# A change to a kernel

A Trainium2 kernel in raw Bass. Each change is traced through the code before it is run; then its result is given, and at the end why.

## The inputs

From the reference program:

~~~python
kernel_name = 'mk_seq_preln_d2_jaxref_r8_3d6d4e'
~~~

The reference program's inputs, by name, type and shape:

~~~text
L0_attn_x: float32 [1, 2048, 128]
L0_attn_w_qkv: float32 [384, 128]
L0_attn_w_proj: float32 [128, 128]
L0_attn_q_norm_w: float32 [8]
L0_attn_k_norm_w: float32 [8]
L0_ffn_w_freq_real: float32 [128, 128]
L0_ffn_w_freq_imag: float32 [128, 128]
L0_ffn_bias: float32 [128]
L1_attn_Wq: float32 [128, 128]
L1_attn_bq: float32 [128]
L1_attn_Wk: float32 [128, 128]
L1_attn_bk: float32 [128]
L1_attn_Wv: float32 [128, 128]
L1_attn_bv: float32 [128]
L1_attn_Wo: float32 [128, 128]
L1_attn_bo: float32 [128]
L1_attn_stdp: float32 [16]
L1_ffn_Wq: float32 [128, 2560]
L1_ffn_Wkv: float32 [128, 5120]
L1_ffn_Ws: float32 [128, 40]
L1_ffn_Wd: float32 [128, 40]
L1_ffn_Wo: float32 [64, 640]
~~~

## The kernel

This version passes the check below. Parts that the changes do not touch are left out, as marked.

~~~python
from contextlib import ExitStack
import numpy as np
import concourse.bass as bass
from concourse import mybir
F32 = mybir.dt.float32
F32R = mybir.dt.float32r
BF16 = mybir.dt.bfloat16
ALU = mybir.AluOpType
ACT = mybir.ActivationFunctionType
AX = mybir.AxisListType
P = 128
T = 2048
NT = T // P
D = 128
CH = 512
NC = T // CH
TPC = CH // P
H0, D0 = 16, 8
GH = 4
NG = H0 // GH
H1, E1, D1 = 8, 5, 64
TOP = 3
LN_EPS = 1e-5
RMS_EPS = 1e-6
NEG = -1e30
NP0, NP1 = 6, 5
NS = 2
M1 = NT // 2
U1 = NC * M1
ACC = 6
RING = (4, 5, 7)
MAX0 = (-1.5, 6.0, 21.0, 44.0)
PROJ1 = (2.05, 20.5)
STAGE1 = (2.2, 3.0, 3.7)
SHARE = 704
MAX1 = 2.0
def preparation0():
    out, late = [], None
    for g in range(NG):
        out += [(("stagek", g), 3), (("k", g, 0), 1), (("k", g, 1), 1)]
        if late:
            out.append((late, 1))
        out += [(("stageq", g), 3), (("q", g, 0), 1)]
        if g == 0:
            out += [(("rest", 0), 1), (("rest", 1), 1)]
        late = None
        for c in range(NC):
            if c + 1 < NC:
                out.append((("q", g, c + 1), 1))
            if c + 2 < NC:
                out.append((("k", g, c + 2), 1))
            items = []
            for i in range(TPC):
                for b in range(c + 1):
                    n = min(GH, TPC // (i + 1)) if b == c else 1
                    items += [(("max", g, c, i, b, h, n), 1) for h in range(0, GH, n)]
            if late:
                items.insert(5, (late, 1))
            out += items + [(("m", g, c), 0.5)]
            late = ("q2", g, c)
    return out + [(late, 1)]
def preparation1():
    out = []
    for h in range(H1):
        u = U1 * h
        out.append((u - U1 - 4, ("w", h)))
        start, step = u - U1 + PROJ1[0], (PROJ1[1] - PROJ1[0]) / NT
# ... lines 68 to 75 left out
        for c in range(NC):
            end = u + M1 * c - MAX1
            start = end - M1 if c > 1 else u - MAX1 + 0.4 if c else u - U1 + PROJ1[1] + STAGE1[2] + 0.9
            items = [("max", h, TPC * c + i, b) for i in range(TPC) for b in range(NC)]
            out += [(start + (end - start) * k / len(items), item) for k, item in enumerate(items)]
            out += [(end, ("m", h, c)), (end + 1, ("q2", h, c))]
    return sorted(out, key=lambda p: p[0])
def paced(preparation, units):
    places = {("q2", 0, c): MAX0[c] for c in range(NC)}
    places |= {("q2", g, NC - 1): units * g + MAX0[-1] for g in range(1, NG)}
    at, knots, costs = 0.0, [(0.0, -30.0)], []
    for step, cost in preparation:
        if step in places:
            knots.append((at, places[step]))
        costs.append(at)
        at += cost
    return [(float(np.interp(a, *zip(*knots))), step) for a, (step, _) in zip(costs, preparation)]
def merge(preparation, units, foreground):
    seq, i = [], 0
    for u in range(2 * units):
        while i < len(preparation) and preparation[i][0] < u / 2:
            seq.append(preparation[i][1])
            i += 1
        seq += foreground(u // 2, u % 2)
    assert i == len(preparation)
    return seq
class Ring:
    def __init__(self, seq, by_dve, by_act):
        self.turn, self.read, self.by_act, self.order = {}, {}, by_act, []
        counts = {True: 0, False: 0}
        for step in seq:
            if step[0] in by_dve + by_act:
                a = step[0] in by_act
                counts[a] += 1
                self.turn[step], self.read[step] = len(self.order), counts[a]
                self.order.append(step)
    def bank(self, step):
        return RING[self.turn[step] % len(RING)]
def build(nc, A):
    ctx = ExitStack()
    with ctx:
        def sem(name):
            return ctx.enter_context(nc.semaphore(name))
        def sbuf(stack, name, shape, dt=F32):
            return stack.enter_context(nc.sbuf_tensor(name, shape, dt))
        ps = ctx.enter_context(nc.psum_tensor("ps", [P, 8, CH], F32))
        x = sbuf(ctx, "x", [P, NT, D])
        ident = sbuf(ctx, "ident", [P, P])
        eps = sbuf(ctx, "eps", [P, 2])
        stats = sbuf(ctx, "stats", [P, NT, 6])
        meanvar = sbuf(ctx, "meanvar", [P, NT, 2])
        std = sbuf(ctx, "std", [P, NT])
        rstd = sbuf(ctx, "rstd", [P, NT])
        oT = sbuf(ctx, "oT", [P, 2, CH])
        fold = sbuf(ctx, "fold", [P, D1])
        ones = sbuf(ctx, "ones", [P, 1])
        wgate = sbuf(ctx, "wgate", [P, 2, H1 * E1])
        wout = sbuf(ctx, "wout", [P, 3, D])
        wlin = sbuf(ctx, "wlin", [P, 4, D])
        blin = sbuf(ctx, "blin", [P, 3, D])
        bqcol = sbuf(ctx, "bqcol", [P, 1])
        stdp = sbuf(ctx, "stdp", [P, 3, H0])
        blockm = sbuf(ctx, "blockm", [P, D])
        bd = sbuf(ctx, "bd", [P, 2, D])
        bsum = sbuf(ctx, "bsum", [P, H0])
        lden = sbuf(ctx, "lden", [P, 2, TPC, H0])
        l0 = ExitStack()
        s0 = lambda name, shape, dt=F32: sbuf(l0, name, shape, dt)
        identb = s0("identb", [P, P], BF16)
        masksb = s0("masksb", [P, 2, P], BF16)
        wqkv = s0("wqkv", [P, 3 * D])
        wproj = s0("wproj", [P, D])
# ... lines 148 to 155 left out
        stageq = s0("stageq", [P, NT, GH, 32])
        stagek = s0("stagek", [P, NT, GH, 32])
        stagev = s0("stagev", [P, 2, NT, GH, 32])
        qT = s0("qT", [P, 2, T], F32R)
        early = ExitStack()
# ... lines 161 to 174 left out
        linear.close()
        qkv = s0("qkv", [P, NT, 3 * D])
        linear = ExitStack()
        qfT = sbuf(linear, "qfT", [P, T])
# ... lines 179 to 214 left out
        on = s1("on", [P, TPC, D1])
# ... lines 216 to 221 left out
        sq1 = s1("sq1", [P, TPC, P])
        sq2 = s1("sq2", [P, TPC, P])
        k1T = s1("k1T", [P, 2, T], F32R)
        k2T = s1("k2T", [P, 2, T], F32R)
        q1T = s1("q1T", [P, 2, T], F32R)
        q2T = s1("q2T", [P, 2, T], F32R)
        l1.close()
        s_load = sem("s_load")
        s_load1 = sem("s_load1")
        s_w = sem("s_w")
        s_out = sem("s_out")
        s_const = sem("s_const")
        s_pconst = sem("s_pconst")
        s_dve = sem("s_dve")
        s_pool = sem("s_pool")
        s_act = sem("s_act")
        s_mv = sem("s_mv")
        s_std = sem("s_std")
        s_xn = sem("s_xn")
        s_tp = sem("s_tp")
        s_xnT = sem("s_xnT")
        s_qkv = sem("s_qkv")
        s_qkvev = sem("s_qkvev")
        s_ms = sem("s_ms")
        s_rms = sem("s_rms")
        s_roped = sem("s_roped")
        s_stagek = sem("s_stagek")
        s_stageq = sem("s_stageq")
        s_stagev = sem("s_stagev")
        s_turn0 = sem("s_turn0")
        s_read0d = sem("s_read0d")
        s_read0a = sem("s_read0a")
        s_turn1 = sem("s_turn1")
        s_read1d = sem("s_read1d")
        s_read1a = sem("s_read1a")
        s_m = sem("s_m")
        s_sc = sem("s_sc")
        s_exp = sem("s_exp")
        s_av = sem("s_av")
        s_oT = sem("s_oT")
        s_pj = sem("s_pj")
# ... lines 263 to 292 left out
        STEPS0 = [(c, jt) for c in range(NC) for jt in range(TPC * (c + 1))]
        N0 = len(STEPS0)
        LAST0 = [TPC * (c + 1) * (c + 2) // 2 for c in range(NC)]
        def foreground0(u, half):
            if half == 0:
                return [("S", u)] if u < 2 * N0 * NG else []
            seq = []
            k = u // 2 - 2
# ... lines 301 to 308 left out
        def foreground1(u, half):
            if half == 0:
                return [("S", u)] if u < U1 * H1 else []
            seq = []
            if 0 <= u - 2 < U1 * H1:
                seq += [("V", u - 2), ("D", u - 2)]
                if (u - 1) % M1 == 0:
                    seq.append(("O", (u - 1) // M1 - 1))
            if 0 <= u - 4 < U1 * H1 and (u - 3) % M1 == 0:
                seq.append(("F", (u - 3) // M1 - 1))
            return seq
# ... lines 320 to 334 left out
        SEQ0 = merge(by_place(paced(preparation0(), 2 * N0) + after0), 2 * N0 * NG + 36, foreground0)
        NORM = {step: i for i, step in enumerate(
# ... lines 337 to 342 left out
        def wait_read(eng, ring, step):
            a, d = (s_read0a, s_read0d) if ring is ring0 else (s_read1a, s_read1d)
            eng.wait_ge(a if step[0] in ring.by_act else d, ring.read[step])
        def wait_turn(eng, ring, step):
            eng.wait_ge(s_turn0 if ring is ring0 else s_turn1, ring.turn[step] + 1)
        def diag(c, jt):
            return max(0, P * (jt - TPC * c))
        def wait_experts(eng, m):
            if m < NT and m % 2:
                eng.wait_ge(s_gaddv, (m + 1) // 2)
            else:
                eng.wait_ge(s_gadd, m // 2 + 1 if m < NT else m - NT // 2 + 1)
        PAIRS = {r: slice((r - 1) * (2 * E1 - r) // 2, r * (2 * E1 - r - 1) // 2) for r in range(1, E1)}
# ... lines 356 to 368 left out
        first, rest = slice(0, GH), slice(GH, H0)
        def heads(i, hs):
            n = hs.stop - hs.start
            hh = slice(H0 * i + hs.start, H0 * i + hs.stop)
            a = qkv[:, :, 0:2 * D].rearrange("p n (h d) -> p n h d", d=D0)[:, :, hh, :]
            w = normw[:, i, :].unsqueeze(1).unsqueeze(1).to_broadcast([P, NT, n, D0])
            cos, sin = (rope[:, :, r, :].unsqueeze(2).to_broadcast([P, NT, n, D0 // 2]) for r in range(2))
            return a, ms[:, :, hh], tmp[:, :, hh, :], w, cos, sin
        def norm_and_rotate(eng, order_after, hs):
            half = D0 // 2
            parts = [heads(i, hs) for i in range(2)]
            for a, m, t, w, cos, sin in parts:
                ins = eng.tensor_tensor(a, a, m.unsqueeze(3).to_broadcast(list(a.shape)), ALU.mult)
            order_after(ins)
            for a, m, t, w, cos, sin in parts:
                ins = eng.tensor_tensor(a, a, w, ALU.mult)
            order_after(ins)
            for a, m, t, w, cos, sin in parts:
                eng.tensor_tensor(t[:, :, :, 0:half], a[:, :, :, 0:half], sin, ALU.mult)
                ins = eng.tensor_tensor(t[:, :, :, half:D0], a[:, :, :, half:D0], sin, ALU.mult)
            order_after(ins)
            for a, m, t, w, cos, sin in parts:
                eng.tensor_tensor(a[:, :, :, 0:half], a[:, :, :, 0:half], cos, ALU.mult)
                ins = eng.tensor_tensor(a[:, :, :, half:D0], a[:, :, :, half:D0], cos, ALU.mult)
            order_after(ins)
            for a, m, t, w, cos, sin in parts:
                eng.tensor_tensor(a[:, :, :, 0:half], a[:, :, :, 0:half], t[:, :, :, half:D0], ALU.subtract)
                ins = eng.tensor_tensor(a[:, :, :, half:D0], a[:, :, :, half:D0], t[:, :, :, 0:half], ALU.add)
            return ins
        block = ctx.enter_context(nc.Block())
        @block.sync
        def _(sp):
            sp.dma_start(x[:], A["x"].rearrange("(n p) d -> p n d", p=P)).then_inc(s_load, 16)
            sp.dma_start(ident[:], A["ident"]).then_inc(s_load, 16)
            sp.dma_start(wqkv[:], A["wqkvT"]).then_inc(s_load, 16)
            sp.dma_start(normw[:, 0, :], A["qnw"].partition_broadcast(P)).then_inc(s_load, 16)
            sp.dma_start(normw[:, 1, :], A["knw"].partition_broadcast(P)).then_inc(s_load, 16)
            sp.dma_start(rope[:], A["rope"].rearrange("(n p) a f -> p n a f", p=P)).then_inc(s_load, 16)
            sp.dma_start(masks[:], A["masks"].rearrange("a p q -> p a q")).then_inc(s_load, 16)
            sp.dma_start(wproj[:], A["wprojT"]).then_inc(s_load, 16)
            sp.dma_start(dft[:], A["dft"].rearrange("a p q -> p a q")).then_inc(s_load, 16)
            sp.dma_start(wfreq[:, 0, :], A["wre"]).then_inc(s_load, 16)
            sp.dma_start(wfreq[:, 1, :], A["wim"]).then_inc(s_load, 16)
            sp.dma_start(bias0[:], A["bias0"].partition_broadcast(P)).then_inc(s_load, 16)
            for i, name in enumerate(["lWq", "lWk", "lWv", "lWo"]):
                sp.dma_start(wlin[:, i, :], A[name]).then_inc(s_load1, 16)
            for i, name in enumerate(["lbk", "lbv", "lbo"]):
                sp.dma_start(blin[:, i, :], A[name].partition_broadcast(P)).then_inc(s_load1, 16)
            sp.dma_start(bqcol[:], A["lbq"].rearrange("(p a) -> p a", a=1)).then_inc(s_load1, 16)
            sp.dma_start(stdp[:, 0, :], A["stdp"].partition_broadcast(P)).then_inc(s_load1, 16)
            sp.dma_start(blockm[:], A["blockm"]).then_inc(s_load1, 16)
            sp.dma_start(wgate[:, 0, :], A["Ws"]).then_inc(s_load1, 16)
            sp.dma_start(wgate[:, 1, :], A["Wd"]).then_inc(s_load1, 16)
            for i in range(3):
                r = min(P, E1 * D1 - P * i)
                sp.dma_start(wout[0:r, i, :], A["Wo"][P * i:P * i + r, :]).then_inc(s_load1, 16)
            sp.dma_start(fold[:], A["fold"]).then_inc(s_load1, 16)
            sp.wait_ge(s_res, NC)
            for h in range(H1):
                if h:
                    sp.wait_ge(s_wh, h)
                c0 = h * E1 * D1
                sp.dma_start(wraw[:, 0, :], A["Wq"][:, c0:c0 + E1 * D1]).then_inc(s_w, 16)
                for i in range(2):
                    c1 = i * H1 * E1 * D1 + c0
                    sp.dma_start(wraw[:, 1 + i, :], A["Wkv"][:, c1:c1 + E1 * D1]).then_inc(s_w, 16)
            out_v = A["out"].rearrange("(n p) d -> p n d", p=P)
            for c in range(NC):
                wait_read(sp, ring1, ("y", TPC * (c + 1) - 1))
                sp.dma_start(out_v[:, TPC * c:TPC * (c + 1), :], x[:, TPC * c:TPC * (c + 1), :]).then_inc(s_out, 16)
            sp.wait_ge(s_out, 16 * NC)
        @block.tensor
        def _(pe):
            def transpose_tiles(src, ready, count):
                for c in range(NC):
                    pe.wait_ge(ready, count(c))
                    for i in range(TPC):
                        n = TPC * c + i
                        mm = pe.transpose(ps[:, c, P * i:P * (i + 1)], src[:, n, :], ident[:])
                    mm.then_inc(s_tp, 1)
# ... lines 449 to 466 left out
            def take(ring, step):
                turn = ring.turn[step]
                if turn >= len(RING):
                    wait_read(pe, ring, ring.order[turn - len(RING)])
                return ring.bank(step)
            def chunk_transposes(ring, step, src, rows=P):
                b = take(ring, step)
                for i in range(TPC):
                    mm = pe.transpose(ps[0:rows, b, P * i:P * (i + 1)], src(i), ident[:])
                return mm
            for step in SEQ0:
# ... lines 478 to 520 left out
                elif kind == "V":
                    k = step[1]
                    g, (c, jt) = k // N0, STEPS0[k % N0]
                    off = diag(c, jt)
                    pe.wait_ge(s_stagev, g + 1)
                    pe.wait_ge(s_exp, 2 * k + 2)
                    if jt == 0 and g * NC + c:
                        pe.wait_ge(s_oT, g * NC + c)
                    for h in range(GH):
                        u = 2 * k + h // 2
                        mm = pe.matmul(ps[32 * h:32 * h + 32, ACC, off:CH], stagev[:, g % 2, jt, h, :],
                                       pbuf0[:, u % NP0, h % 2, off:CH], start=jt == 0, stop=jt == TPC * (c + 1) - 1,
                                       tile_position=(0, 32 * h))
                    mm.then_inc(s_av, 1)
                elif kind == "F":
                    _, g, c = step
# ... lines 537 to 540 left out
                elif kind in ("at", "lt", "lt2"):
                    c = step[1]
                    if kind == "at":
                        wait_read(pe, ring0, ("F", NG - 1, c))
                    else:
                        pe.wait_ge(s_xn, NC + NORM["sd" if kind == "lt" else "sd2", c] + 1)
                    chunk_transposes(ring0, step, lambda i: xn[:, TPC * c + i, :]).then_inc(s_turn0, 1)
                elif kind == "lin":
# ... lines 549 to 576 left out
            def numerators(c):
                if c >= 1:
                    pe.wait_ge(s_lden, c)
                for i in range(TPC):
                    n = TPC * c + i
                    pe.matmul(ps[:, c, P * i:P * (i + 1)], qfT[:, P * n:P * (n + 1)], bd[:, 0, :],
                              start=True, stop=True)
                    mm = pe.matmul(ps[:, 5, H0 * i:H0 * (i + 1)], qfT[:, P * n:P * (n + 1)], bsum[:],
                                   start=True, stop=True)
                mm.then_inc(s_lin, 1)
# ... lines 587 to 599 left out
            def transposes3(c):
                pe.wait_ge(s_xn, NC + NORM["sd3", c] + 1)
                for i in range(TPC):
                    mm = pe.transpose(ps[:, c, P * i:P * (i + 1)], xn[:, TPC * c + i, :], ident[:])
                mm.then_inc(s_tp, 1)
            def logits(c):
                pe.wait_ge(s_xnT, NC + c + 1)
                for i in range(TPC):
                    n = TPC * c + i
                    mm = pe.matmul(ps[:, 4 + c, 80 * i:80 * (i + 1)], xnT[:, P * n:P * (n + 1)],
                                   wgate[:, :, :].rearrange("p a f -> p (a f)"), start=True, stop=True)
                mm.then_inc(s_g1, 1)
# ... lines 612 to 624 left out
            for step in SEQ1:
# ... lines 626 to 650 left out
                elif kind == "S":
# ... lines 652 to 656 left out
                    for i in range(2):
                        b = 2 * (u % NS) + i
                        t = slice(P * (2 * m + i), P * (2 * m + i + 1))
                        q = slice(CH * c, CH * (c + 1))
                        pe.matmul(ps[:, b, :], k1T[:, h % 2, t], q1T[:, h % 2, q], start=True, stop=False)
                        mm = pe.matmul(ps[:, b, :], k2T[0:D1 + 1, h % 2, t], q2T[0:D1 + 1, h % 2, q],
# ... lines 663 to 675 left out
                elif kind == "F":
# ... lines 677 to 680 left out
                    for i in range(TPC):
                        t = slice(P * i, P * (i + 1))
                        pe.matmul(ps[:, bank, D1 * i:D1 * (i + 1)], oT[:, m % 2, t], fold[:],
                                  start=i == 0, stop=True, skip_group_check=True)
                    for i in range(TPC):
                        t = slice(P * i, P * (i + 1))
                        o = ps[:, bank, TPC * D1 + i:TPC * D1 + i + 1]
                        mm = pe.matmul(o, den[:, m % 2, 0, t], ones[:], start=False, stop=True, skip_group_check=True)
# ... lines 689 to 692 left out
                    pe.wait_ge(s_z, 2 * (NC * (H1 - 1) + n // TPC + 1))
                    for i in range(3):
                        r = min(P, E1 * D1 - P * i)
                        mm = pe.transpose(ps[0:r, bank, P * i:P * (i + 1)],
                                          z[:, n, :, :].rearrange("p e d -> p (e d)")[:, P * i:P * i + r], ident[:])
                    mm.then_inc(s_turn1, 1)
                elif kind == "y":
                    n = step[1]
                    bank = take(ring1, step)
                    wait_read(pe, ring1, ("zt", n))
                    for i in range(3):
                        r = min(P, E1 * D1 - P * i)
                        mm = pe.matmul(ps[:, bank, 0:D], zT[0:r, n % 2, i, :], wout[0:r, i, :],
                                       start=i == 0, stop=i == 2)
                    mm.then_inc(s_turn1, 1)
        @block.scalar
        def _(act):
            msg = ms[:].rearrange("p n (a h) -> p n a h", a=2)
            def deviation(tiles, count):
                act.wait_ge(s_mv, count)
                nc.scalar.activation(std[:, tiles], meanvar[:, tiles, 1], ACT.Sqrt, bias=eps[:, 0:1]).then_inc(s_std, 1)
            deviation(slice(0, NT), 1)
            for c in range(NC):
                act.wait_ge(s_tp, c + 1)
                nc.scalar.activation(xnT[:, CH * c:CH * (c + 1)], ps[:, c, :], ACT.Copy).then_inc(s_xnT, 1)
            for n in range(NT):
                act.wait_ge(s_qkv, n + 1)
                nc.scalar.activation(qkv[:, n, :], ps[:, 4 + n % 4, 0:3 * D], ACT.Copy).then_inc(s_qkvev, 1)
            act.wait_ge(s_ms, 1)
            nc.scalar.activation(msg[:, :, :, 0:GH], msg[:, :, :, 0:GH], ACT.Sqrt, bias=eps[:, 1:2],
                                 scale=1.0 / D0).then_inc(s_rms, 1)
            act.wait_ge(s_mixw, 1)
            nc.scalar.activation(ab[:], ps[:, 0:2, 0:P], ACT.Copy).then_inc(s_mixc, 1)
            act.wait_ge(s_mixw, 2)
            nc.scalar.activation(mix[:], ps[:, 2, 0:P], ACT.Copy, scale=1.0 / D).then_inc(s_mixc, 1)
            act.wait_ge(s_load1, 16 * 16)
            nc.scalar.activation(stdp[:, 1, :], stdp[:, 0, :], ACT.Exp, scale=-1.0).then_inc(s_lina, 1)
            act.wait_ge(s_pconst, 1)
            for step in SEQ0:
                kind = step[0]
                if kind in ("k", "q", "q2"):
                    _, g, c = step
                    wait_turn(act, ring0, step)
                    if g >= 2:
                        act.wait_ge(s_sc, 2 * N0 * (g - 1))
                    b = ring0.bank(step)
                    if kind == "k":
                        if g == 1:
                            act.wait_ge(s_pconst, 2)
                        for h in range(GH):
                            rows = slice(32 * h, 32 * h + 32)
                            ins = nc.scalar.activation(kM[g % 2][rows, h, CH * c:CH * (c + 1)], ps[rows, b, :],
                                                       ACT.Copy)
# ... lines 746 to 749 left out
                elif kind == "S":
                    u = step[1]
                    off = diag(*STEPS0[u // 2 % N0])
                    act.wait_ge(s_sc, u + 1)
                    if u >= NP0:
                        act.wait_ge(s_av, (u - NP0) // 2 + 1)
                    b = 2 * (u % NS)
                    nc.scalar.activation(pbuf0[:, u % NP0, :, off:CH], ps[:, b:b + 2, off:CH], ACT.Exp,
                                         scale=float(D0) ** -0.5).then_inc(s_exp, 1)
                elif kind == "O":
                    _, g, c = step
                    m = g * NC + c
                    act.wait_ge(s_av, N0 * g + LAST0[c])
                    if m >= 2:
                        wait_turn(act, ring0, ("F", (m - 2) // NC, (m - 2) % NC))
                    nc.scalar.activation(oT[:, m % 2, :], ps[:, ACC, :], ACT.Copy).then_inc(s_oT, 1)
                elif step == ("rest", 0):
                    act.wait_ge(s_ms, 2)
                    nc.scalar.activation(msg[:, :, :, GH:], msg[:, :, :, GH:], ACT.Sqrt, bias=eps[:, 1:2],
                                         scale=1.0 / D0).then_inc(s_rms, 1)
                elif kind in ("at", "lt", "lt2"):
                    c = step[1]
                    wait_turn(act, ring0, step)
                    nc.scalar.activation(xnT[:, CH * c:CH * (c + 1)], ps[:, ring0.bank(step), :],
                                         ACT.Copy).then_inc(s_read0a, 1)
                elif kind in ("sd", "sd2"):
                    deviation(slice(TPC * step[1], TPC * (step[1] + 1)), 2 + NORM[step])
                elif kind == "ex":
                    i = step[1]
                    if i % 3 == 0:
                        wait_read(act, ring0, ("lin", i))
                    else:
                        act.wait_ge(s_lq, i - i // 3)
                    w = 2 * D if i % 3 else CH
                    nc.scalar.activation(lt[:, i % 2, 0, 0:w], lt[:, i % 2, 0, 0:w], ACT.Exp).then_inc(s_lina, 1)
            def tokens(c):
                act.wait_ge(s_tp, NC + c + 1)
                q = slice(CH * c, CH * (c + 1))
                nc.scalar.activation(xh[:, q], ps[:, c, :], ACT.Copy)
                nc.scalar.activation(xnT[:, q], ps[:, c, :], ACT.Copy).then_inc(s_xnT, 1)
            for c in range(NC + 1):
                if c < NC:
                    act.wait_ge(s_at, c + 1)
                    nc.scalar.activation(aT[:, CH * c:CH * (c + 1)], ps[:, c, :], ACT.Copy).then_inc(s_aT, 1)
                if c:
                    deviation(slice(TPC * (c - 1), TPC * c), 2 + NORM["sd3", c - 1])
                if c >= 3:
                    tokens(c - 3)
            tokens(2)
            tokens(3)
            act.wait_ge(s_xl, NC)
            for c in range(NC):
                act.wait_ge(s_g1, c + 1)
                nc.scalar.activation(sig[:, :, TPC * c:TPC * (c + 1)].rearrange("p a n h e -> p a n (h e)"),
                                     ps[:, 4 + c, 0:80 * TPC].rearrange("p (n a f) -> p a n f", n=TPC, a=2), ACT.Exp,
                                     scale=-1.0).then_inc(s_g2, 1)
            for step in SEQ1:
                kind = step[0]
                if kind == "hi":
                    _, h, c = step
                    tiles = slice(TPC * c, TPC * (c + 1))
                    wait_experts(act, NT * h + TPC * (c + 1) - 1)
                    if h == 0:
                        wait_experts(act, TPC * (c + 1) - 2)
                    if h or c:
                        wait_turn(act, ring1, ("t", h, c - 1, 2) if c else ("t", h - 1, NC - 1, 2))
                    nc.scalar.activation(sk1[:].rearrange("p n (a d) -> p n a d", a=2).bitcast(F32R),
                                         h_qk[:, 1, tiles, :].unsqueeze(2).to_broadcast([P, TPC, 2, D1]), ACT.Copy)
                    nc.scalar.activation(sq1[:, :, 0:D1].bitcast(F32R), h_qk[:, 0, tiles, :],
                                         ACT.Copy).then_inc(s_hi1, 1)
                elif kind == "t":
                    _, h, c, w = step
                    wait_turn(act, ring1, step)
                    if h >= 2:
                        act.wait_ge(s_sc1, U1 * (h - 1))
                    rows, q = slice(0, D1 if w == 1 else P), slice(CH * c, CH * (c + 1))
                    if w == 2:
                        nc.scalar.activation(q2T[0:D1, h % 2, q], ps[0:D1, ring1.bank(step), :], ACT.Copy)
# ... lines 828 to 856 left out
                    nc.scalar.activation(zT[:, n % 2, 0:2, :].rearrange("p a t -> p (a t)"), ps[:, b, 0:2 * P],
                                         ACT.Copy)
                    nc.scalar.activation(zT[0:64, n % 2, 2, :], ps[0:64, b, 2 * P:3 * P], ACT.Copy).then_inc(s_read1a, 1)
        @block.vector
        def _(dve):
            v = nc.vector
            order = [0]
            def link(ins):
                order[0] += 1
                ins.then_inc(s_dve, 1)
                dve.wait_ge(s_dve, order[0])
            def statistics(first, count):
                for n in range(first, first + count):
                    ins = v.bn_stats(stats[:, n, :], x[:, n, :])
                link(ins)
                for n in range(first, first + count):
                    ins = v.bn_aggr(meanvar[:, n, :], stats[:, n, :])
                ins.then_inc(s_mv, 1)
            def norm(first, count, done):
                dve.wait_ge(s_std, done)
                link(v.reciprocal(rstd[:, first:first + count], std[:, first:first + count]))
                for n in range(first, first + count):
                    ins = v.tensor_scalar(xn[:, n, :], x[:, n, :], meanvar[:, n, 0:1], rstd[:, n:n + 1],
                                          ALU.subtract, ALU.mult)
                    if n % TPC == TPC - 1:
                        ins.then_inc(s_xn, 1)
            v.memset(eps[:, 0:1], LN_EPS)
            v.memset(eps[:, 1:2], RMS_EPS)
            v.memset(ones[:], 1.0)
            dve.wait_ge(s_load, 16 * 12)
            statistics(0, NT)
            norm(0, NT, 1)
            v.tensor_copy(identb[:], ident[:])
            v.tensor_copy(masksb[:], masks[:])
            v.tensor_scalar(ndft[:], dft[:, 1, :], -1.0, None, ALU.mult).then_inc(s_const, 1)
            dve.wait_ge(s_qkvev, NT)
            def squares(hs):
                for i in range(2):
                    a, _, t, _, _, _ = heads(i, hs)
                    ins = v.tensor_tensor(t, a, a, ALU.mult)
                link(ins)
                for i in range(2):
                    _, m, t, _, _, _ = heads(i, hs)
                    ins = v.tensor_reduce(m, t, AX.X, ALU.add)
                ins.then_inc(s_ms, 1)
            squares(first)
            dve.wait_ge(s_rms, 1)
            for i in range(2):
                m = heads(i, first)[1]
                ins = v.reciprocal(m, m)
            link(ins)
            link(norm_and_rotate(v, link, first))
            dve.wait_ge(s_pconst, 1)
            for step in SEQ0:
                kind = step[0]
                if kind == "stagek":
                    g = step[1]
                    if g:
                        dve.wait_ge(s_roped, 1)
                        wait_turn(dve, ring0, ("k", g - 1, NC - 1))
                    gk = qkv[:, :, D + 32 * g:D + 32 * (g + 1)].rearrange("p n (h d) -> p n h d", d=D0)
                    v.tensor_copy(stagek[:, :, :, D0:2 * D0].bitcast(F32R), gk)
                    link(v.tensor_copy(stagek[:, :, :, 0:D0].bitcast(F32R), gk))
                    v.tensor_tensor(stagek[:, :, :, 2 * D0:3 * D0], gk, stagek[:, :, :, 0:D0],
                                    ALU.subtract).then_inc(s_stagek, 1)
                elif step == ("rest", 0):
                    squares(rest)
                elif step == ("rest", 1):
                    dve.wait_ge(s_rms, 2)
                    for i in range(2):
                        m = heads(i, rest)[1]
                        ins = v.reciprocal(m, m)
                    ins.then_inc(s_ms, 1)
                elif kind == "stageq":
                    g = step[1]
                    if g:
                        wait_turn(dve, ring0, ("q2", g - 1, NC - 1))
                    gq = qkv[:, :, 32 * g:32 * (g + 1)].rearrange("p n (h d) -> p n h d", d=D0)
                    v.tensor_copy(stageq[:, :, :, 2 * D0:3 * D0].bitcast(F32R), gq)
                    v.tensor_copy(stageq[:, :, :, 0:D0].bitcast(F32R), gq)
# ... lines 937 to 947 left out
                elif kind == "m":
# ... lines 949 to 953 left out
                    v.tensor_scalar(stageq[:, TPC * c:TPC * (c + 1), :, 24:25].bitcast(F32R), mx[:].unsqueeze(3),
                                    -1.0, None, ALU.mult).then_inc(s_m, 1)
                elif kind == "F":
                    _, g, c = step
# ... lines 958 to 960 left out
                    o = ps[:, ring0.bank(step), :].rearrange("p (n h r) -> p n h r", n=TPC, h=GH)
                    link(v.reciprocal(rden[:].unsqueeze(3), o[:, :, :, D0:D0 + 1]))
                    dst = xn[:, TPC * c:TPC * (c + 1), 32 * g:32 * (g + 1)].rearrange("p n (h d) -> p n h d", d=D0)
                    v.tensor_tensor(dst, o[:, :, :, 0:D0], rden[:].unsqueeze(3).to_broadcast([P, TPC, GH, D0]),
                                    ALU.mult).then_inc(s_read0d, 1)
                elif kind in ("pj", "mix"):
                    c = step[1]
                    xc = x[:, TPC * c:TPC * (c + 1), :]
                    wait_turn(dve, ring0, step)
                    v.tensor_tensor(xc, ps[:, ring0.bank(step), :].rearrange("p (n d) -> p n d", n=TPC), xc,
                                    ALU.add).then_inc(s_read0d, 1)
                    wait_read(dve, ring0, step)
                    if kind == "mix":
                        v.tensor_tensor(xc, xc, bias0[:].unsqueeze(1).to_broadcast([P, TPC, D]),
                                        ALU.add).then_inc(s_res, 1)
                        dve.wait_ge(s_res, c + 1)
                    statistics(TPC * c, TPC)
                elif kind in ("ln", "ln2"):
                    c = step[1]
                    wait_read(dve, ring0, ("at" if kind == "ln" else "lt", c))
                    norm(TPC * c, TPC, 2 + NORM["sd" + kind[2:], c])
                elif kind == "lin":
                    i = step[1]
                    wait_turn(dve, ring0, step)
                    if i == 0:
                        dve.wait_ge(s_stagev, NG)
                        dve.wait_ge(s_sc, 2 * N0 * (NG - 1))
                        dve.wait_ge(s_load1, 16 * 16)
                        v.memset(vf[:, :, D:D + 1], 1.0)
                        v.memset(vf[:, :, D + 1:D + 2], 0.0)
                    if i >= 2:
                        dve.wait_ge(s_lind, i - 1)
                    b = ring0.bank(step)
                    if i % 3 == 0:
                        v.tensor_scalar(lt[:, i % 2, 0, :], ps[:, b, :], bqcol[:, 0:1], 0.0, ALU.add, ALU.min)
                        v.tensor_scalar(lt[:, i % 2, 1, :], ps[:, b, :], bqcol[:, 0:1], 0.0, ALU.add,
                                        ALU.max).then_inc(s_read0d, 1)
                        continue
                    n = TPC * (i // 3) + 2 * (i % 3 - 1)
                    kv = ps[:, b, :].rearrange("p (n a d) -> p n a d", n=2, a=2)
                    z0, z1 = (lt[:, i % 2, a, 0:2 * D].rearrange("p (n d) -> p n d", n=2) for a in range(2))
                    bk, bv = (blin[:, a, :].unsqueeze(1).to_broadcast([P, 2, D]) for a in range(2))
                    v.tensor_tensor(z1, kv[:, :, 0, :], bk, ALU.add)
                    v.tensor_tensor(vf[:, n:n + 2, 0:D], kv[:, :, 1, :], bv, ALU.add).then_inc(s_read0d, 1)
                    wait_read(dve, ring0, step)
                    link(v.tensor_scalar(z0, z1, 0.0, None, ALU.min))
                    v.tensor_scalar(z1, z1, 0.0, None, ALU.max).then_inc(s_lq, 1)
                elif kind == "el":
                    i = step[1]
# ... lines 1010 to 1014 left out
                    else:
# ... lines 1016 to 1018 left out
                        z0, z1 = (lt[:, i % 2, a, 0:2 * D].rearrange("p (n d) -> p n d", n=2) for a in range(2))
                    v.tensor_tensor(out, z0, z1, ALU.add).then_inc(s_lind, 1)
            link(v.tensor_scalar(stdp[:, 1, :], stdp[:, 1, :], 1.0, None, ALU.add))
            link(v.reciprocal(stdp[:, 2, :], stdp[:, 1, :]))
            link(v.tensor_tensor(bd[:, 1, :].rearrange("p (h d) -> p h d", d=D0),
                                 blockm[:].rearrange("p (h d) -> p h d", d=D0),
# ... lines 1025 to 1027 left out
            v.tensor_tensor(bd[:, 0, :], ps[:, 4, 0:D], bd[:, 1, :], ALU.mult)
            v.tensor_scalar(bsum[:], blockm[:].rearrange("p (h d) -> p h d", d=D0)[:, :, 0], ps[:, 4, D:D + 1], None,
                            ALU.mult).then_inc(s_lind, 1)
            dve.wait_ge(s_lind, items + 1)
            def quotients(c):
                dve.wait_ge(s_lin, 2 + c)
                ld = lden[:, c % 2]
                v.tensor_scalar(ld, ps[:, 5, 0:TPC * H0].rearrange("p (n h) -> p n h", n=TPC), 1e-6, None,
                                ALU.add).then_inc(s_lden, 1)
                dve.wait_ge(s_lden, c + 1)
                link(v.reciprocal(ld, ld))
                v.tensor_tensor(a_n[:, TPC * c:TPC * (c + 1), :].rearrange("p n (h d) -> p n h d", d=D0),
                                ps[:, c, :].rearrange("p (n h d) -> p n h d", n=TPC, h=H0),
                                ld.unsqueeze(3).to_broadcast([P, TPC, H0, D0]), ALU.mult).then_inc(s_lind, 1)
            def residual(c):
                dve.wait_ge(s_pj, c + 1)
                xc = x[:, TPC * c:TPC * (c + 1), :]
                ins = v.tensor_tensor(xc, ps[:, 6 + c % 2, :].rearrange("p (n d) -> p n d", n=TPC), xc, ALU.add)
                ins.then_inc(s_res, 1)
                dve.wait_ge(s_res, NC + c + 1)
                link(v.tensor_tensor(xc, xc, blin[:, 2, :].unsqueeze(1).to_broadcast([P, TPC, D]), ALU.add))
                statistics(TPC * c, TPC)
            for c in range(NC + 1):
                if c < NC:
                    quotients(c)
                if c:
                    residual(c - 1)
                if c >= 2:
                    norm(TPC * (c - 2), TPC, 2 + NORM["sd3", c - 2])
            norm(TPC * (NC - 1), TPC, 2 + NORM["sd3", NC - 1])
            dve.wait_ge(s_g2, NC)
            v.memset(sq2[:], 0.0)
            link(v.memset(k2T[D1:D1 + 1, :, :].bitcast(F32), 1.0))
            def gates():
                sigs = sig[:].rearrange("p a n h e -> p (a n h) e")
                link(v.tensor_scalar(sig[:], sig[:], 1.0, None, ALU.add))
                link(v.reciprocal(sig[:], sig[:]))
                for r in range(1, E1):
                    ins = v.tensor_tensor(beats[:].rearrange("p a n h e -> p (a n h) e")[:, :, PAIRS[r]],
                                          sigs[:, :, r:E1], sigs[:, :, 0:E1 - r], ALU.is_gt)
                ins.then_inc(s_sig, 1)
                dve.wait_ge(s_sig, 1)
                link(ranks(v, link, 1))
                dve.wait_ge(s_rank, 1)
                link(v.tensor_scalar(rank[:], rank[:], TOP - 0.5, None, ALU.is_lt))
                v.tensor_copy(maskd[:], rank[:, 1])
                for i, a in enumerate((1, 0)):
                    ins = v.tensor_tensor(gate[:, :, i, :, :], sig[:, a], rank[:, a], ALU.mult)
                link(ins)
            for step in SEQ1:
# ... lines 1078 to 1087 left out
                elif kind == "proj":
# ... lines 1089 to 1096 left out
                    if m < NT and m % 2 and j == 2:
                        wait_read(dve, ring1, step)
                        g = gt[:, m % 2].rearrange("p j e d -> p j d e")
                        v.tensor_reduce(h_qk[:, :, n, :], g[:, 0:2], AX.X, ALU.add)
                        v.tensor_reduce(h_v[:, 0, n, :], g[:, 2], AX.X, ALU.add).then_inc(s_gaddv, 1)
                elif kind == "lo":
                    _, h, c = step
                    tiles = slice(TPC * c, TPC * (c + 1))
                    dve.wait_ge(s_hi1, NC * h + c + 1)
                    v.tensor_tensor(sk2[:, :, 0:D1], h_qk[:, 1, tiles, :], sk1[:, :, 0:D1], ALU.subtract)
                    v.tensor_tensor(sq1[:, :, D1:P], h_qk[:, 0, tiles, :], sq1[:, :, 0:D1],
                                    ALU.subtract).then_inc(s_st1, 1)
                elif kind == "max":
# ... lines 1110 to 1114 left out
                elif kind == "m":
# ... lines 1116 to 1123 left out
                    link(v.tensor_reduce(mx1[:], mxp1[:], AX.X, ALU.max))
                    v.tensor_scalar(sq2[:, :, D1:D1 + 1].bitcast(F32R), mx1[:].unsqueeze(2), -1.0, None,
                                    ALU.mult).then_inc(s_m1, 1)
                elif kind == "D":
# ... lines 1128 to 1136 left out
                    else:
                        dve.wait_ge(s_den1, u)
                        v.tensor_tensor(dn, dn, w, ALU.add).then_inc(s_den1, 1)
                elif kind == "F":
                    m = step[1]
# ... lines 1142 to 1145 left out
                    b = ring1.bank(step)
                    link(v.reciprocal(rd1[:], ps[:, b, TPC * D1:TPC * (D1 + 1)]))
                    v.tensor_tensor(on[:], ps[:, b, 0:TPC * D1].rearrange("p (n d) -> p n d", n=TPC),
                                    rd1[:].unsqueeze(2).to_broadcast([P, TPC, D1]), ALU.mult).then_inc(s_read1d, 1)
                elif kind == "y":
                    n = step[1]
                    wait_turn(dve, ring1, step)
                    v.tensor_tensor(x[:, n, :], ps[:, ring1.bank(step), 0:D], x[:, n, :],
                                    ALU.add).then_inc(s_read1d, 1)
        @block.gpsimd
        def _(pool):
            g_ = nc.gpsimd
            order = [0]
            def link(ins):
                order[0] += 1
                ins.then_inc(s_pool, 1)
                pool.wait_ge(s_pool, order[0])
            g_.memset(stageq[:, :, :, 24:32], 0.0)
            g_.memset(stagek[:, :, :, 24:25], 1.0)
            g_.memset(stagek[:, :, :, 25:32], 0.0)
            g_.memset(stagev[:, :, :, :, D0:D0 + 1].rearrange("p b n h r -> p (b n h) r"), 1.0)
            g_.memset(stagev[:, :, :, :, D0 + 1:32].rearrange("p b n h r -> p (b n h) r"), 0.0)
            g_.memset(kM0[:].bitcast(F32), 0.0).then_inc(s_pconst, 1)
            pool.wait_ge(s_pconst, 1)
            pool.wait_ge(s_qkvev, NT)
            for g in range(NG):
                if g == 1:
                    pool.wait_ge(s_ms, 3)
                    norm_and_rotate(g_, link, rest).then_inc(s_roped, 1)
                    pool.wait_ge(s_roped, 1)
                    g_.memset(kM1[:].bitcast(F32), 0.0).then_inc(s_pconst, 1)
                    pool.wait_ge(s_pconst, 2)
                if g >= 2:
                    pool.wait_ge(s_av, N0 * (g - 1))
                gv = qkv[:, :, 2 * D + 32 * g:2 * D + 32 * (g + 1)].rearrange("p n (h d) -> p n h d", d=D0)
                g_.tensor_copy(stagev[:, g % 2, :, :, 0:D0], gv).then_inc(s_stagev, 1)
                pool.wait_ge(s_stagev, g + 1)
            for c in range(NC):
                pool.wait_ge(s_xnT, NC + c + 1)
                q = slice(CH * c, CH * (c + 1))
                g_.tensor_tensor(xl[:, q], xnT[:, q], xh[:, q].bitcast(F32), ALU.subtract).then_inc(s_xl, 1)
            pool.wait_ge(s_xl, NC)
            pool.wait_ge(s_g2, NC)
            pool.wait_ge(s_sig, 1)
            ranks(g_, link, 0).then_inc(s_rank, 1)
            link(g_.memset(z[:], 0.0))
            for step in SEQ1:
                if step[0] == "proj" and step[3] == 2:
                    _, h, n, _j = step
                    m = NT * h + n
                    if m < NT and m % 2:
                        continue
                    wait_read(pool, ring1, step)
                    if h and n == 0:
                        pool.wait_ge(s_st1, NC * h)
                    if h >= 2 and n == 0:
                        pool.wait_ge(s_av1, U1 * (h - 1))
                    t = gt[:, m % 2]
                    link(g_.tensor_tensor(gs[:], t[:, :, 0:2, :], t[:, :, 2:4, :], ALU.add))
                    link(g_.tensor_tensor(gsum[:], gs[:, :, 0, :], gs[:, :, 1, :], ALU.add))
                    g_.tensor_tensor(h_qk[:, :, n, :], gsum[:, 0:2, :], t[:, 0:2, 4, :], ALU.add)
                    g_.tensor_tensor(h_v[:, h % 2, n, :], gsum[:, 2, :], t[:, 2, 4, :], ALU.add).then_inc(s_gadd, 1)
                elif step[0] == "D":
                    u = step[1]
                    mc, m = u // M1, u % M1
                    pool.wait_ge(s_exp1, u + 1)
                    w, dn = (a.rearrange("p a q -> p (a q)")[:, SHARE:]
                             for a in (pbuf1[:, u % NP1, :, :], den[:, mc % 2, :, :]))
                    if m == 0:
                        if mc >= 2:
                            wait_turn(pool, ring1, ("F", mc - 2))
                        g_.tensor_copy(dn, w).then_inc(s_den1p, 1)
                    else:
                        pool.wait_ge(s_den1p, u)
                        g_.tensor_tensor(dn, dn, w, ALU.add).then_inc(s_den1p, 1)
                    if m == M1 - 1:
                        pool.wait_ge(s_den1p, u + 1)
                        pool.wait_ge(s_den1, u + 1)
                        dn = den[:, mc % 2, 0, :]
                        g_.tensor_tensor(dn, dn, den[:, mc % 2, 1, :], ALU.add).then_inc(s_den1s, 1)
                elif step[0] == "F":
                    mc = step[1]
                    h, c = mc // NC, mc % NC
                    wait_read(pool, ring1, step)
                    tiles = slice(TPC * c, TPC * (c + 1))
                    g_.tensor_tensor(onm[:], on[:].unsqueeze(2).to_broadcast([P, TPC, E1, D1]),
                                     maskd[:, tiles, h, :].unsqueeze(3).to_broadcast([P, TPC, E1, D1]),
                                     ALU.mult).then_inc(s_z, 1)
                    pool.wait_ge(s_z, 2 * mc + 1)
                    g_.tensor_tensor(z[:, tiles], z[:, tiles], onm[:], ALU.add).then_inc(s_z, 1)
                    pool.wait_ge(s_z, 2 * mc + 2)
_INPUTS = {
    "x": "L0_attn_x", "qnw": "L0_attn_q_norm_w", "knw": "L0_attn_k_norm_w", "wre": "L0_ffn_w_freq_real",
# ... lines 1239 to 1242 left out
_TRANSPOSED = {"wqkvT": "L0_attn_w_qkv", "wprojT": "L0_attn_w_proj", "lWq": "L1_attn_Wq", "lWk": "L1_attn_Wk",
# ... lines 1244 to 1258 left out
def kernel(**inputs):
# ... lines 1260 to 1268 left out
    aps = {k: nc.dram_tensor(f"in_{k}", a.shape, mybir.dt.from_np(a.dtype), kind="ExternalInput").ap()
           for k, a in arrays.items()}
    aps["out"] = nc.dram_tensor("out_0", (T, D), F32, kind="ExternalOutput").ap()
# ... lines 1272 to 1275 left out
~~~

## The check

Each version is built for the chip and then run in the instruction-level simulator with its race detector on. The run must end, and the outputs must be finite and agree with the reference within bounds. A version can fail by a data race, a semaphore race, a deadlock, NaN or inf, wrong values, a read of memory that it has not written, or a refusal by the build. The simulator fills memory that was never written with NaN and refuses most reads of bytes that still belong to an earlier tile.

## Change 1, to the kernel above

~~~diff
--- before.py
+++ after.py
@@ -33,7 +33,7 @@
 PROJ1 = (2.05, 20.5)
 STAGE1 = (2.2, 3.0, 3.7)
 SHARE = 704
-MAX1 = 2.0
+MAX1 = 1.6
 def preparation0():
     out, late = [], None
     for g in range(NG):
@@ -237,6 +237,7 @@
         s_act = sem("s_act")
         s_mv = sem("s_mv")
         s_std = sem("s_std")
+        s_rstd = sem("s_rstd")
         s_xn = sem("s_xn")
         s_tp = sem("s_tp")
         s_xnT = sem("s_xnT")
@@ -708,10 +709,8 @@
         @block.scalar
         def _(act):
             msg = ms[:].rearrange("p n (a h) -> p n a h", a=2)
-            def deviation(tiles, count):
-                act.wait_ge(s_mv, count)
-                nc.scalar.activation(std[:, tiles], meanvar[:, tiles, 1], ACT.Sqrt, bias=eps[:, 0:1]).then_inc(s_std, 1)
-            deviation(slice(0, NT), 1)
+            act.wait_ge(s_mv, 1)
+            nc.scalar.activation(std[:], meanvar[:, :, 1], ACT.Sqrt, bias=eps[:, 0:1]).then_inc(s_std, 1)
             for c in range(NC):
                 act.wait_ge(s_tp, c + 1)
                 nc.scalar.activation(xnT[:, CH * c:CH * (c + 1)], ps[:, c, :], ACT.Copy).then_inc(s_xnT, 1)
@@ -772,8 +771,6 @@
                     wait_turn(act, ring0, step)
                     nc.scalar.activation(xnT[:, CH * c:CH * (c + 1)], ps[:, ring0.bank(step), :],
                                          ACT.Copy).then_inc(s_read0a, 1)
-                elif kind in ("sd", "sd2"):
-                    deviation(slice(TPC * step[1], TPC * (step[1] + 1)), 2 + NORM[step])
                 elif kind == "ex":
                     i = step[1]
                     if i % 3 == 0:
@@ -791,8 +788,6 @@
                 if c < NC:
                     act.wait_ge(s_at, c + 1)
                     nc.scalar.activation(aT[:, CH * c:CH * (c + 1)], ps[:, c, :], ACT.Copy).then_inc(s_aT, 1)
-                if c:
-                    deviation(slice(TPC * (c - 1), TPC * c), 2 + NORM["sd3", c - 1])
                 if c >= 3:
                     tokens(c - 3)
             tokens(2)
@@ -872,9 +867,7 @@
                 for n in range(first, first + count):
                     ins = v.bn_aggr(meanvar[:, n, :], stats[:, n, :])
                 ins.then_inc(s_mv, 1)
-            def norm(first, count, done):
-                dve.wait_ge(s_std, done)
-                link(v.reciprocal(rstd[:, first:first + count], std[:, first:first + count]))
+            def norm(first, count):
                 for n in range(first, first + count):
                     ins = v.tensor_scalar(xn[:, n, :], x[:, n, :], meanvar[:, n, 0:1], rstd[:, n:n + 1],
                                           ALU.subtract, ALU.mult)
@@ -885,7 +878,9 @@
             v.memset(ones[:], 1.0)
             dve.wait_ge(s_load, 16 * 12)
             statistics(0, NT)
-            norm(0, NT, 1)
+            dve.wait_ge(s_std, 1)
+            link(v.reciprocal(rstd[:], std[:]))
+            norm(0, NT)
             v.tensor_copy(identb[:], ident[:])
             v.tensor_copy(masksb[:], masks[:])
             v.tensor_scalar(ndft[:], dft[:, 1, :], -1.0, None, ALU.mult).then_inc(s_const, 1)
@@ -978,7 +973,8 @@
                 elif kind in ("ln", "ln2"):
                     c = step[1]
                     wait_read(dve, ring0, ("at" if kind == "ln" else "lt", c))
-                    norm(TPC * c, TPC, 2 + NORM["sd" + kind[2:], c])
+                    dve.wait_ge(s_rstd, NORM["sd" + kind[2:], c] + 1)
+                    norm(TPC * c, TPC)
                 elif kind == "lin":
                     i = step[1]
                     wait_turn(dve, ring0, step)
@@ -1053,8 +1049,10 @@
                 if c:
                     residual(c - 1)
                 if c >= 2:
-                    norm(TPC * (c - 2), TPC, 2 + NORM["sd3", c - 2])
-            norm(TPC * (NC - 1), TPC, 2 + NORM["sd3", NC - 1])
+                    dve.wait_ge(s_rstd, NORM["sd3", c - 2] + 1)
+                    norm(TPC * (c - 2), TPC)
+            dve.wait_ge(s_rstd, NORM["sd3", NC - 1] + 1)
+            norm(TPC * (NC - 1), TPC)
             dve.wait_ge(s_g2, NC)
             v.memset(sq2[:], 0.0)
             link(v.memset(k2T[D1:D1 + 1, :, :].bitcast(F32), 1.0))
@@ -1168,18 +1166,29 @@
             g_.memset(kM0[:].bitcast(F32), 0.0).then_inc(s_pconst, 1)
             pool.wait_ge(s_pconst, 1)
             pool.wait_ge(s_qkvev, NT)
-            for g in range(NG):
-                if g == 1:
+            def deviation(step):
+                tiles = slice(TPC * step[1], TPC * (step[1] + 1))
+                pool.wait_ge(s_mv, 2 + NORM[step])
+                g_.tensor_scalar(rstd[:, tiles], meanvar[:, tiles, 1], LN_EPS, -0.5, ALU.add,
+                                 ALU.pow).then_inc(s_rstd, 1)
+            for step in SEQ0:
+                if step == ("rest", 1):
                     pool.wait_ge(s_ms, 3)
                     norm_and_rotate(g_, link, rest).then_inc(s_roped, 1)
                     pool.wait_ge(s_roped, 1)
                     g_.memset(kM1[:].bitcast(F32), 0.0).then_inc(s_pconst, 1)
                     pool.wait_ge(s_pconst, 2)
-                if g >= 2:
-                    pool.wait_ge(s_av, N0 * (g - 1))
-                gv = qkv[:, :, 2 * D + 32 * g:2 * D + 32 * (g + 1)].rearrange("p n (h d) -> p n h d", d=D0)
-                g_.tensor_copy(stagev[:, g % 2, :, :, 0:D0], gv).then_inc(s_stagev, 1)
-                pool.wait_ge(s_stagev, g + 1)
+                elif step[0] == "stagek":
+                    g = step[1]
+                    if g >= 2:
+                        pool.wait_ge(s_av, N0 * (g - 1))
+                    gv = qkv[:, :, 2 * D + 32 * g:2 * D + 32 * (g + 1)].rearrange("p n (h d) -> p n h d", d=D0)
+                    g_.tensor_copy(stagev[:, g % 2, :, :, 0:D0], gv).then_inc(s_stagev, 1)
+                    pool.wait_ge(s_stagev, g + 1)
+                elif step[0] in ("sd", "sd2"):
+                    deviation(step)
+            for c in range(NC):
+                deviation(("sd3", c))
             for c in range(NC):
                 pool.wait_ge(s_xnT, NC + c + 1)
                 q = slice(CH * c, CH * (c + 1))
~~~

### Trace

1. The diff, hunk by hunk.
- `MAX1` goes from 2.0 to 1.6. It moves the places of layer 1's `max`, `m` and `q2` steps in `preparation1`, and so SEQ1, ring1 turns and the order on PE, ACT and DVE.
- A semaphore `s_rstd` is added.
- ACT: the initial `deviation` becomes one inline Sqrt over `std`. The `sd`, `sd2` and `sd3` deviations (wait `s_mv`, write `std`, increment `s_std`) are removed.
- DVE: `norm` loses its `s_std` wait and reciprocal. The first use keeps them inline; later uses wait on `s_rstd`.
- Pool: `deviation` computes `rstd` from `meanvar` with add and pow. The stagev loop becomes a walk of SEQ0, and four `sd3` deviations follow it.

2. Pool walk. The old order was stagev 0, rotate rest and memset kM1, stagev 1, 2, 3. `preparation0` lists `("stagek", 0)`, later `("rest", 1)`, then `("stagek", 1)`, 2 and 3, so the walk keeps that order. Could `pool.wait_ge(s_ms, 3)` hang? DVE increments `s_ms` in `squares(first)`, in `squares(rest)` at rest 0, and after the reciprocal at rest 1. None of these needs the pool's rotation; DVE first waits for `s_roped` at stagek 1. For g = 2 the wait is `s_av` >= N0 and for g = 3 it is 2·N0, as before. No cycle here.

3. `s_rstd` counts. `deviation` waits for `s_mv` >= 2 + NORM: 2 for the first, 13 for the twelfth if there are three groups of four. DVE increments `s_mv` once at the start and once per `statistics`. The pool increments `s_rstd` once per step, and DVE waits for NORM + 1, that is 1 up to 12. The NORM definition is partly left out, but the removed ACT calls used the same steps, order and `2 + NORM` counts. `s_std` now reaches 1, and its only printed wait is 1. The count closes.

4. Bytes of `rstd` and `meanvar`. Can the pool overwrite `rstd[:, tiles]` while an earlier norm still reads it? `statistics` for that chunk comes later on DVE, `link(ins)` waits for its bn_stats, and bn_aggr raises `s_mv` after that. The Trainium skill gives VectorE a strict FIFO queue, and the earlier norm's `s_xn` has also passed through PE and back by then. The next bn_aggr into the chunk comes after a norm that waited on `s_rstd`, so the pool's read of `meanvar` is over. The first `rstd` is written by the linked DVE reciprocal. No unwritten read.

5. Operand legality. `meanvar[:, tiles, 1]` and `rstd[:, tiles]` are both [128, 4] in SBUF, fp32, with immediate scalars; no PSUM is touched. `(var + 1e-5) ** -0.5` equals the removed Sqrt plus reciprocal. The Trainium skill does not say whether the pool runs pow; nothing printed forbids it, and some doubt remains.

6. ACT without its waits. `at`, `lt` and `lt2` still wait for their turn, `tokens` waits on `s_tp`, and the `aT` copies wait on `s_at`. PE's transposes wait on `s_xn`, which follows DVE's norm and the pool. The xnT writes therefore remain ordered after their earlier PE reads.

7. `MAX1` and the first use of q2. `q2` is placed at `end + 1` = u + 8c − 0.6, formerly −1.0. The foreground S of that chunk is at u + 8c, and `merge` emits preparation with place below it first. So q2 still precedes S. For c = 1 the maxes start at u − 1.2, after `("m", h, 0)` at u − 1.6.

8. For c > 1, `start = end - M1`, which is meant to equal the place of the previous chunk's `m`. A tie is kept in order, because `sorted` is stable and `("m", h, c - 1)` is appended earlier. With 2.0 every number was an exact integer. Does the tie survive 1.6? Take units of 2^-52, where 1.6 is stored as 0x1999999999999a.

9. h = 0, u = 0.
- c = 1: 8 − 1.6 is 0x66666666666666, on a grid of 4 units; the halfway case rounds to even and ends in 0x68.
- c = 2: 16 − 1.6 is 0xE6666666666666, grid 8, rounding to 0xE6666666666668. Minus 8 gives an ending of 0x68, equal to the c = 1 place. The tie holds.
- c = 3: 24 − 1.6 is 0x166666666666666, grid 16, rounding to an ending of 0x60. Minus 8 is exact: 0xE6666666666660.
The start for c = 3 is 0xE6666666666660, below `("m", 0, 2)` at 0xE6666666666668. In decimals, 14.399999999999999 against 14.4.

10. Other heads. For h = 1 the ends 38.4, 46.4 and 54.4 all lie in [32, 64), so one grid applies and the tie holds. h = 2 and 3 stay in [64, 128), and h = 4 to 7 in [128, 256). Only h = 0 between c = 2 and c = 3 flips. Its k = 0 item has place `start + 0`, so `("max", 0, 12, 0)` now precedes `("m", 0, 2)`. The k = 1 item is half a unit later and stays behind.

11. Effect on DVE. Both places fall between 14 and 14.5, so `merge` puts no foreground between them; at most a preparation item at nearly that very place could fall there. The bodies of `max` and the start of `m` are left out; the printed part of `m` begins with `link(v.tensor_reduce(mx1[:], mxp1[:], AX.X, ALU.max))`, a read of the whole of `mxp1`. The `max` items are what feed it, per tile of a chunk and block b. If tile 12 shares the slot of tile 8, as one `mxp1` reused per chunk implies, the early max writes an `mxp1` slot just before this reduce reads it.

12. Is that pair ordered? An `m` that waits for its own chunk's last item, `("max", 0, 11, 3)`, waits for a `ring.read` count short of the early item's. The Trainium skill warns that DVE's drain does not make a same-engine read-after-write safe without a semaphore, and elsewhere the code puts a `link` or another wait between such a pair. The early write is then unordered with the reduce: a data race. Whether a left-out line of `m` links an instruction in between cannot be read.

13. Are the values also wrong? Tile 8's block-0 maximum would be replaced by tile 12's, but the maximum is only a softmax shift, used alike by numerator and denominator. Finite, agreeing values are likely, so the value fault ranks below the race. Ring turns and read counts come from one SEQ1, so PE and DVE still agree on banks and no deadlock follows.

14. Weighing. The pool's `rstd` path closes through `s_mv` and `s_rstd`. The rounding flip at h = 0, c = 3 is certain from printed lines; its consequence rests on a single `mxp1` and an `m` that waits only for its own maxes. The forecast is a data race on `mxp1` on DVE, with a pass possible if the left-out lines order the pair.

Verdict before the run: it fails with a data race (chance of passing: 27 in 100).

### Result

The version was refused by the build.

~~~text
AssertionError: tensor_scalar on nc.gpsimd: op0=add and op1=pow must each be one of bypass, add, subtract, mult, max, min, is_equal, is_gt, is_ge, is_le, is_lt, the Pool engine's TENSOR_SCALAR op set (neuron-cc: NCC_IXCG966 "Instruction engine check failed (Pool)"; a bit-vector op pair is a Vector-engine-only form there, NCC_IBIR766). not_equal and the bit-vector ops run on nc.vector.tensor_scalar; divide, pow, mod and abs_max on neither engine's tensor_scalar
  line 1281, in kernel: build(nc, aps)
  line 1153, in build: @block.gpsimd
  line 1189, in _: deviation(step)
  line 1172, in deviation: g_.tensor_scalar(rstd[:, tiles], meanvar[:, tiles, 1], LN_EPS, -0.5, ALU.add,
~~~

## Trying a fix

The build refuses `g_.tensor_scalar` in Pool's `deviation`: its `op0=add` is allowed, its `op1=pow` is not, and `nc.vector.tensor_scalar` has no pow either. The change set this off by replacing Sqrt and reciprocal with that line. Step 5 left the point as a doubt. The repair must yield `rstd` on Pool from add and mult alone, keeping ACT free of the deviations: an exponent-based first guess, then three Newton steps, each dependent pair linked. `std` is free after the first reciprocal, and `meanvar[:, tiles, 1]` is scratch since `norm` reads only column 0. The refusal also hid steps 8 to 10: 24 - 1.6 - 8 rounds below 16 - 1.6. Writing `start` as the previous `end` expression restores that tie and keeps `MAX1` at 1.6.

~~~diff
--- before.py
+++ after.py
@@ -76,5 +76,5 @@
         for c in range(NC):
             end = u + M1 * c - MAX1
-            start = end - M1 if c > 1 else u - MAX1 + 0.4 if c else u - U1 + PROJ1[1] + STAGE1[2] + 0.9
+            start = u + M1 * (c - 1) - MAX1 if c > 1 else u - MAX1 + 0.4 if c else u - U1 + PROJ1[1] + STAGE1[2] + 0.9
             items = [("max", h, TPC * c + i, b) for i in range(TPC) for b in range(NC)]
             out += [(start + (end - start) * k / len(items), item) for k, item in enumerate(items)]
@@ -1170,6 +1170,17 @@
                 tiles = slice(TPC * step[1], TPC * (step[1] + 1))
                 pool.wait_ge(s_mv, 2 + NORM[step])
-                g_.tensor_scalar(rstd[:, tiles], meanvar[:, tiles, 1], LN_EPS, -0.5, ALU.add,
-                                 ALU.pow).then_inc(s_rstd, 1)
+                t, hv, y = meanvar[:, tiles, 1], std[:, tiles], rstd[:, tiles]
+                link(g_.tensor_scalar(hv, t, LN_EPS, None, ALU.add))
+                link(g_.tensor_scalar(y.bitcast(mybir.dt.int32), hv.bitcast(mybir.dt.int32), -0.5, 1597463007.0,
+                                      ALU.mult, ALU.add))
+                for k in range(3):
+                    link(g_.tensor_tensor(t, y, y, ALU.mult))
+                    link(g_.tensor_tensor(t, t, hv, ALU.mult))
+                    link(g_.tensor_scalar(t, t, -0.5, 1.5, ALU.mult, ALU.add))
+                    ins = g_.tensor_tensor(y, y, t, ALU.mult)
+                    if k < 2:
+                        link(ins)
+                ins.then_inc(s_rstd, 1)
+                pool.wait_ge(s_rstd, NORM[step] + 1)
             for step in SEQ0:
                 if step == ("rest", 1):
~~~

Every Pool operation is now add or mult. The guess is within about 4 percent, and three Newton steps bring it to fp32 rounding. `s_rstd` still rises once per step, and the links order the scratch bytes; no memory is added. The main risk is the int32 view: the build may refuse it beside float immediates, or the cast may behave otherwise. Left-out lines around `NORM` and the layer 1 maxes weigh less. A pass is more likely than not. Chance of passing: 68 in 100.

The patched version passed the check.

The run confirms that Pool's `deviation` builds and gives agreeing values without pow; the patched version was not run on a chip. The patch cures the refusal and gives up no part of the change, at 14 instructions per step. "From add and mult alone" is too narrow: the message allows more ops. "Every Pool operation is now add or mult" is false: `xl` uses `ALU.subtract`. The `start` hunk was not tested alone, and its race rests on left-out lines.

## Why change 1 failed

The assertion's op set decides the case: for a `tensor_scalar` on Pool, both ops are looked up, and one outside the set stops the build. It fires while the Pool program is being written, so no semaphore count, ring order or value was tried. Before the change these lines were safe because ACT took the square root with Sqrt and DVE the reciprocal.

On a chip. The build refuses this version, so no program exists and nothing reaches a chip.

The trace in hindsight. Step 5 had the deciding line and let it go: "nothing printed forbids it". It checked memory, dtype and shape, and kept the ALU op as a doubt only. Step 14 then closed the `rstd` path through semaphores. The printed code gave a warning: no printed `tensor_scalar` of the earlier kernel uses `ALU.pow`, and its printed Pool block has no `tensor_scalar` at all.

Steps 11 and 12 built the forecast on an assumed shared `mxp1` slot and an assumed wait inside `m`. The rounding in steps 8 to 10 recounts correctly, so one `max` does move ahead of `("m", 0, 2)`. The refused build never reached the race detector, and the patched version puts that `max` back behind `m`, so no run shown here bears out the race or rules it out.

Step 6 also misstates one wait: the `at` transposes wait through `wait_read(pe, ring0, ("F", NG - 1, c))`, not on `s_xn`; this had no part in the refusal.

To carry over. When a change moves arithmetic to the Pool engine, check each ALU op against the set allowed for that instruction on that engine before checking its waits. An op outside the set can sometimes be replaced by a chain of allowed ones, with each dependent pair linked.
